# A change to a kernel

A Trainium2 kernel in raw Bass. Each change is traced through the code before it is run; then its result is given, and at the end why.

## The inputs

From the reference program:

~~~python
kernel_name = 'mk_flamingo_gated_d4_seqx_r8_b2ec23'
~~~

The reference program's inputs, by name, type and shape:

~~~text
x: float32 [16, 56, 256]
ctx_512: float32 [16, 1500, 64]
g_xattn: float32 [4]
g_ffn: float32 [4]
L0_xattn_Wq: float32 [256, 256]
L0_xattn_Wkv_expand: float32 [512, 64]
L0_xattn_Wout: float32 [256, 256]
L0_ffn_gate_w: float32 [64, 256]
L0_ffn_e_bias: float32 [64]
L0_ffn_w1: float32 [64, 128, 256]
L0_ffn_w2: float32 [64, 256, 128]
L0_ffn_shared_up_w: float32 [512, 256]
L0_ffn_shared_down_w: float32 [256, 512]
L1_xattn_Wq: float32 [2048, 256]
L1_xattn_w_kc_q: float32 [16, 128, 192]
L1_xattn_w_kc_kv: float32 [16, 128, 64]
L1_xattn_W_qr: float32 [16, 192, 64]
L1_xattn_W_kr: float32 [16, 64, 64]
L1_xattn_Wo: float32 [256, 2048]
L1_ffn_w_gate: float32 [1024, 256]
L1_ffn_w_up: float32 [1024, 256]
L1_ffn_w_down: float32 [256, 1024]
L1_ffn_ln_weight: float32 [1024]
L2_xattn_Wq: float32 [2048, 256]
L2_xattn_w_kc_q: float32 [16, 128, 192]
L2_xattn_w_kc_kv: float32 [16, 128, 64]
L2_xattn_W_qr: float32 [16, 192, 64]
L2_xattn_W_kr: float32 [16, 64, 64]
L2_xattn_Wo: float32 [256, 2048]
L2_ffn_gate_w: float32 [16, 256]
L2_ffn_w_gate: float32 [16, 176, 256]
L2_ffn_w_up: float32 [16, 176, 256]
L2_ffn_w_down: float32 [16, 256, 176]
L3_xattn_Wq: float32 [2048, 256]
L3_xattn_w_kc_q: float32 [16, 128, 192]
L3_xattn_w_kc_kv: float32 [16, 128, 64]
L3_xattn_W_qr: float32 [16, 192, 64]
L3_xattn_W_kr: float32 [16, 64, 64]
L3_xattn_Wo: float32 [256, 2048]
L3_ffn_rms_weight: float32 [256]
L3_ffn_router_w: float32 [256, 8]
L3_ffn_w_gate: float32 [8, 256, 128]
L3_ffn_w_up: float32 [8, 256, 128]
L3_ffn_w_down: float32 [8, 128, 256]
L3_ffn_sw_gate: float32 [256, 128]
L3_ffn_sw_up: float32 [256, 128]
L3_ffn_sw_down: float32 [128, 256]
~~~

## The kernel

This version passes the check below. Parts that the changes do not touch are left out, as marked.

~~~python
from itertools import count
import numpy as np
import concourse.bass as bass
from concourse import mybir
F32, F32R, BF16 = mybir.dt.float32, mybir.dt.float32r, mybir.dt.bfloat16
ALU = mybir.AluOpType
ACT = mybir.ActivationFunctionType
AX = mybir.AxisListType
P = 128
B, S, D = 16, 56, 256
T = B * S
NT = T // P
# ... lines 13 to 32 left out
FIRST = 10
# ... lines 34 to 39 left out
class Flag:
    def __init__(self, nc, name, events, after=None):
        self.sem = after.sem if after else nc.alloc_semaphore(name)
        first = after.last if after else 0
        self.value = {k: first + n + 1 for n, k in enumerate(events)}
        self.last = first + len(self.value)
    def at(self, *event):
        return self.sem, self.value[event]
# ... lines 48 to 65 left out
    def at(self, *load):
        return self.sems[self.slot[load]], self.value[load]
class Memory:
    def __init__(self, nc):
        self.nc, self.at, self.end, self.n = nc, (nc.sbuf_base + 31) // 32 * 32, nc.sbuf_usable_end, 0
    def take(self, name, shape, dt):
        size = int(np.prod(shape[1:])) * (2 if dt == BF16 else 4)
        self.n += 1
        t = self.nc.alloc_sbuf_tensor_at(f"{name}_{self.n}", list(shape), dt, offset=self.at)
# ... lines 75 to 82 left out
def constants():
    f = np.float32
    c = {}
    c["ident"] = np.eye(P, dtype=f)
# ... lines 87 to 107 left out
def fold_order(layer, nbuf):
    pairs = H // 2
    steps = [[("fload", layer, p) for p in range(max(nbuf - 1, 1))]]
    for p in range(pairs):
        ahead = [("fload", layer, p + nbuf - 1)] if nbuf > 1 and p + nbuf - 1 < pairs else []
        behind = [("fload", layer, p + 1)] if nbuf == 1 and p + 1 < pairs else []
        steps.append(ahead + [("fu", layer, p)])
        if layer == 2:
            steps.append([("fm", layer, p)] + behind)
        else:
            steps += [[("fm", layer, p)], [("fg", layer, p)], [("fa", layer, p)] + behind]
    return steps
def context_order():
    steps = []
    for b in range(B):
        first = [("cstore", b - 1)] if b > 0 else []
        first += [("cload", b + 5)] if b + 5 < B else []
        first += [("crot", b + 3)] if b + 3 < B else []
# ... lines 126 to 128 left out
        steps += [first + [("cturn", b, 0)], delta + turn, last, [("cturn", b, 1)], []]
    return steps + [[("cstore", B - 1)]]
def expert_order(blocks, side):
# ... lines 132 to 137 left out
    for k in range(len(slots) + 3):
# ... lines 139 to 149 left out
        for x in {0: (), 1: (), 2: (), 3: (0,), 4: (1, 2), 5: (3, 4, 5)}.get(k, (k,)):
# ... lines 151 to 154 left out
        for x in downs.get(k, (k - 3,) if k > steady else ()):
# ... lines 156 to 175 left out
def sparse_order(side, last):
# ... lines 177 to 195 left out
    order += [("route", 6)] + [("st", 0, a) for a in range(4)] + [("crot", 1), ("route", 7), ("disp", 0, 0), ("swrite",), ("route", 8), ("disp", 0, 1)]
# ... lines 197 to 199 left out
    for g in range(NG):
# ... lines 201 to 203 left out
        steps = [([("gsl", 0)] if g == 0 else []) + [("ups", g)] + (pick(0) if g == 0 else []), pick(q) if g > 0 else [("gturn", 0)],
                 [("comb", q - 1)] if g > 0 else [], ([("disp", g + 1, 0)] if more else []) + st(0) + (pick(1) if g == 0 else []),
                 [("downs", q), ("downs", q + 1)], (pick(q + 1) if g > 0 else []) + st(1), [("comb", q)],
                 ([("disp", g + 1, 1)] if more else []) + st(2), [("downs", q + 2), ("downs", q + 3)],
# ... lines 208 to 225 left out
    for folds, tasks in TAIL:
        for _ in range(folds):
# ... lines 228 to 231 left out
def core_order(merged):
    makes = [("make", 0, mt, 1) for mt in range(H // 2)] if merged else []
    first = [("first", 0, p) for p in range(FIRST)]
    order = [("high", 0), ("diag", 0), ("low", 0)] + makes[:1]
    for p, behind in ((0, 0), (2, 1), (4, 2), (5, 3), (7, 4), (9, 5)):
        order += first[p:{0: 2, 2: 4, 4: 5, 5: 7, 7: 9, 9: 10}[p]] + makes[behind + 1:behind + 2]
# ... lines 238 to 268 left out
        order.append(("evict", b) if b + 1 < B else ("div", b))
    return order
def core0_order():
    last = B // 2
    order = [("scores", 0), ("scores", 1), ("soft", 0), ("soft", 1), ("scores", 2), ("sum", 0)]
    for p in range(last):
        order += [("values", p - 1)] if p > 0 else []
        order += [("soft", p + 2)] if p + 2 < last else []
        order.append(("turn", p))
        order += [("scores", p + 3)] if p + 3 < last else []
        order += [("out", p - 1)] if p > 0 else []
        order += [("sum", p + 1)] if p + 1 < last else []
    return order + [("values", last - 1), ("out", last - 1)]
def bit_order(fold):
    order, fold = [("qin", 0), ("in", 0), ("qin", 1), ("in", 1), ("qin", 2)], list(fold)
    for k in range(NT + 5):
        for task, behind in (("square", 1), ("hidden", 0), ("down", 3), ("turn", 2), ("rms", 1), ("qin", -3), ("in", -2), ("apply", 4),
                             ("ynorm", 5), ("quant", 1)):
            if 0 <= k - behind < NT:
                order.append((task, k - behind))
        for _ in range(2):
            if fold:
                order += fold.pop(0)
    return order + [t for step in fold for t in step]
TAIL = [(4, [("back", 0), ("stats", 0)]), (1, [("stats", 1)]), (1, [("back", 1), ("stats", 2)]), (1, [("apply", 0), ("stats", 3)]),
        (1, [("apply", 1), ("norm", 0), ("stats", 4)]), (1, [("apply", 2), ("norm", 1), ("stats", 5)]),
        (1, [("apply", 3), ("norm", 2), ("stats", 6)]), (1, [("apply", 4), ("norm", 3)]), (1, [("make", 0, 0), ("apply", 5), ("norm", 4)]),
        (1, [("make", 1, 0), ("apply", 6), ("norm", 5)]), (1, [("make", 2, 0), ("norm", 6)]), (1, [("make", 3, 0)]),
        (3, [("make", mt, 0) for mt in range(4, H // 2)])]
SETUP = [("fm", 0), ("turn", 0), ("turn", 1), ("fa", 0), ("turn", 2), ("turn", 3), ("fm", 1), ("turn", 4), ("turn", 5), ("fa", 1), ("turn", 6)]
FOLD_LOADS = ("fload_r", "fload_m", "fload_a")
FOLD_BUFS = {1: 4, 2: 1, 3: 1}
FFN_BLOCKS = {0: NB0 - E0, 2: NB2, 3: NB3}
FFN_FREE = {0: NB0 - E0, 2: 0, 3: NB3 - E3}
SWIGLU = {0: False, 2: True, 3: True}
CORES, CORE0 = {n: core_order(n != 2) for n in (1, 2, 3)}, core0_order()
FFN = {0: sparse_order(context_order(), folding_ahead()),
       2: expert_order(NB2, fold_order(3, 1)),
       3: expert_order(NB3, [])}
FFN1_FOLD = fold_order(2, 1)
FFN1 = FFN1_FOLD[0] + bit_order(FFN1_FOLD[1:])
TURN_UNITS = [(2 * p + odd, c) for group in ((0,), (1,), (2,), (3,), (4,), (5,), (6, 7)) for c in range(2) for p in group
              for odd in range(2)]
HEADS_AT = {**{2 * h - 4 - h % 2: h for h in range(2, H - 2)}, 23: H - 2, 24: H - 1}
PRODUCTS_AHEAD, MAXIMA_AHEAD = 6, 4
def first_queries(t):
    return t == ("high", 0)
def first_maxima(n):
    return [("first", 0, p) for p in range(n)]
def behind_rope(n, ahead):
    return [t for t in CORES[n] if n != 2 or not ahead(t)]
TURN_BEHIND = {0: 2, 1: 0, 2: 2, 3: 4}
SPLIT_AT = {0: 3, 2: 1, 3: 1}
EARLY_UP = {2: 5, 3: 4}
LOGITS_BEHIND = {0: 2, 1: 0, 2: 3, 3: 6}
TURNED_NORM = {0: 1, 2: 5, 3: 8}
# ... lines 325 to 331 stand in the diff
    out = []
    for t in order:
        if t == ("up", 0, 0) and SWIGLU[f]:
            continue
        if t[0] == "up":
            out += [(*t, part) for part in range(2 if SWIGLU[f] else 1)]
        elif t[0] == "route" and f == 0 and t[1] == 5:
            out.append(("pos",))
        elif t[0] in ("disp", "gsl", "gturn", "ups", "downs"):
            out.append(t)
        elif t[0] == "norm":
            out.append(("ynorm", t[1]))
        elif t[0] == "route" and t[1] == (7 if f == 0 else 2):
            out += [("turn_gates", a) for a in range(2)]
        elif t[0] in ("fu", "fm", "fg", "fa", "cturn", "in", "ynorm"):
            out.append(t)
        elif t[0] == "turn":
            out += [(*t, a) for a in range(2)]
        elif t[0] == "down" and f == 1:
            out.append(t)
        elif t[0] == "back":
            for g in range(2):
                out.append((*t, g))
                if f == 2:
                    out += [("ynorm", i) for i in (TURNS[t[1]][g] if t[1] else ())]
            if f == 2 and t[1]:
                out += [("ynorm", i) for i in TURNS[1][2]]
    return out
def build(nc, io, out, steps=8):
    mem = Memory(nc)
    psum = nc.alloc_psum_tensor("psum", [P, 8, 512], F32)
    X = mem.take("X", [P, NT, D], F32)
    yh_at = mem.at
    YH = mem.take("YH", [P, KD, T], F32R)
    YL = mem.take("YL", [P, KD, T], F32R)
    yh_end = mem.at
    ident = mem.take("ident", [P, P], F32)
    ones_r = mem.take("ones", [P, P], F32R)
    ones = ones_r[:, :].bitcast(F32)
    exponent = mem.take("exponent", [P, NT], F32)
    gates = mem.take("gates", [P, 8], F32)
    tanh_g = mem.take("tanh_g", [P, 8], F32)
    exp_first = mem.take("exp_first", [P, 1], F32)
    unit = mem.take("w_unit", [P, 3], F32)
    v_at = mem.at
    V = mem.take("V", [P, B, NL * DC], F32)
    v_end = mem.at
    MH = mem.take("MH", [P, H // 2, D], F32R)
    mh_end = mem.at
    ML = mem.take("ML", [P, H // 2, D], F32R)
    norm_at = mem.at
    Y = mem.take("Y", [P, NT, D], F32)
    norm_end = mem.at
    stats = mem.take("stats", [P, NT, 6], F32)
    mv = mem.take("mv", [P, NT, 2], F32)
    rstd = mem.take("rstd", [P, NT], F32)
# ... lines 388 to 395 left out
    def at(where):
        mem.at = where
# ... lines 398 to 411 left out
    KH = [mem.take("KH", [P, L], F32R) for _ in range(3)]
# ... lines 413 to 418 left out
    BH = [mem.take("BH", [P, KD, DQ], F32R) for _ in range(4)]
    BL = [mem.take("BL", [P, KD, DQ], F32R) for _ in range(4)]
    terms = [mem.take("rope_term", [DQH, 4, HT], F32) for _ in range(2)]
    turned = [mem.take("turned", [DQH, 2, HT], F32) for _ in range(4)]
# ... lines 423 to 428 left out
    KL = [mem.take("KL", [P, L], F32R) for _ in range(2)]
    NE = 12
    E = [mem.take("E", [P, T], F32) for _ in range(NE - 5)]
# ... lines 432 to 441 left out
    SA = [mem.take("SA", [P, T], F32) for _ in range(2)]
# ... lines 443 to 447 left out
    E += [mem.take("E", [P, T], F32) for _ in range(3)]
# ... lines 449 to 451 left out
    E += [mem.take("E", [P, T], F32) for _ in range(2)]
# ... lines 453 to 455 left out
    EQ = [mem.take("EQ", [QT, 2, 8, DC], F32) for _ in range(3)]
    ET = [mem.take("ET", [P, T], F32) for _ in range(2)]
    nm0, sum0, rden0 = ([mem.take(n, [QT, 2, 8], F32) for _ in range(3)] for n in ("nm0", "sum0", "rden0"))
# ... lines 459 to 472 left out
    CL += [mem.take("CL", [P, H // 2, P], F32R) for _ in range(2)]
# ... lines 474 to 488 left out
    def fold_tiles(layer, depth):
        bufs = []
        for _ in range(depth):
# ... lines 492 to 505 left out
    SG = [mem.take("sg", [P, I1], F32) for _ in range(2)]
# ... lines 507 to 525 left out
    m["PB"] = [mem.take("slot_of_t", [P, T], BF16) for _ in range(2)]
    m["gs"] = [mem.take("slot_gate", [P, 4], F32) for _ in range(2)]
    m["S"] = [mem.take("S", [P, T], F32R) for _ in range(2)]
# ... lines 529 to 552 left out
    for name, d in (("R", F32), ("HF", F32), ("HH", F32R), ("HL", F32R)):
        m[name] = [mem.take(name, [P, HT], d) for _ in range(4)]
    w_at = mem.at
    assert w_at >= parts_end
    for name, d in (("WS", F32), ("WH", F32R), ("WL", F32R)):
        m[name] = [mem.take(name, [P, 512], d) for _ in range(NS0)]
# ... lines 559 to 564 left out
    m["EW"] = [mem.take("EW", [P, 512], F32) for _ in range(3 * NS0)]
    assert mem.at == after_w
    at(st_end)
    m["H2"] = [mem.take("H2", [P, 512], F32) for _ in range(2)]
    side_at = mem.at
    rot = [mem.take("ctx_rot", [P, NL, DC], F32)]
    kt = [mem.take("kt", [P, L], F32R) for _ in range(2)]
# ... lines 572 to 590 left out
    steps_of = [mem.take("key_steps", [P, (NL - CHAIN) * DC], F32) for _ in range(2)]
# ... lines 592 to 596 left out
    m["XD"] = [mem.take("XD", [P, KD, 512], F32) for _ in range(2)]
    m["YDH"], m["YDL"] = ([mem.take(n, [P, D], F32R) for _ in range(3)] for n in ("YDH", "YDL"))
    assert mem.at <= yh_end
    for f in (2, 3):
# ... lines 601 to 608 left out
        for name, d in (("WS", F32), ("WH", F32R), ("WL", F32R)):
            m[name] = [mem.take(name, [P, 768], d) for _ in range(4)]
# ... lines 611 to 613 left out
        m["R"] = [mem.take("R", [P, HT], F32) for _ in range(4)]
        assert mem.at <= norm_end
        at(base)
        m["GB"] = [mem.take("GB", [P, T], F32) for _ in range(3)]
        m["HF"] = [mem.take("HF", [P, HT], F32) for _ in range(4)]
        m["HH"], m["HL"] = ([mem.take(n, [P, HT], F32R) for _ in range(4)] for n in ("HH", "HL"))
# ... lines 620 to 643 left out
    def flag(name, events, after=None):
# ... lines 645 to 670 left out
    et_made, et_set, valued0 = (flag(n, halves) for n in ("et_made", "et_set", "valued"))
    out0_low, out0_high = flag("out0_low", halves), flag("out0_high", halves)
    small_uses = [(n, *t) for n, t in cores if t[0] in ("first", "max", "max_end", "max_spread", "total")]
# ... lines 674 to 713 left out
    picked_in, xd_set = flag("picked_in", done(FFN[0], "disp")), flag("xd_set", done(FFN[0], "disp"))
# ... lines 715 to 743 left out
    bq_turn, terms_set, turned_set = (flag("", turn_units, x) for x in (gate_made, rms_in, rms_out))
    uq_made, uq_set = (flag("", [(i,) for i in range(H)], x) for x in (up_made, sg_set))
    sq_set, ms_set, rms_set, z_set = (flag("", [(i,) for i in tiles], x) for x in (ss_set, c_set, turned_set, xq_set))
    def one(name, per=1, loads=((),), after=None):
        return Landed(nc, name, 1, [(0, x) for x in loads], per, after)
    ident_in, x_in, g_in = one("ident"), one("x"), one("vectors", 2)
# ... lines 750 to 760 left out
    ss_out = one("", after=tri_in)
    ln_in = one("", after=eb_in)
    rope_q_in = one("", after=ln_in)
    rms_in_w = one("", after=rope_q_in)
    kl_in = Landed(nc, "kl_", 2, [(b % 2, (n, b)) for n in layers for b in range(B)], 2)
    bd_in = one("bd", 2, [(n,) for n in layers])
    wraw_in = Landed(nc, "wraw", 3, [(k, (k,)) for k in range(3)])
    pb_in = Landed(nc, "", 3, [(q % 3, (q,)) for q in range(E0 // 2)], 2, after=wraw_in)
    wq_in = Landed(nc, "", 3, [(k, (k,)) for k in range(3)], after=pb_in)
    heads_in = Landed(nc, "heads", 4, [(g, (g,)) for g in range(4)], 2)
    gate_in, gs_out = one("gate_w", 1, [(f,) for f in experts]), one("gates_out", 1, [(f,) for f in (2, 3)])
    gb_in = Landed(nc, "", 3, [((n - FFN_FREE[f]) % 3, (f, n)) for f, n in per_ffn("gload")], 2, after=wq_in)
    slots_in = one("slots")
    ew_in = Landed(nc, "ew", 12, [(e % 12, (e,)) for e in range(E0)])
    ws_in = Landed(nc, "ws", 4, [(n % 4, (f, n)) for f, n in per_ffn("fetch")])
    x_stored = one("out", 4)
    def upper_free(f, use):
        kind, key = use[0], use[1:]
        if kind == "up":
            n, c, k = key
            return prod_set.at(f, n, c) if k else r_set.at(f, n, c)
        if kind == "turn_gates" or kind == "back":
            return {"turn_gates": gt_set, "back": x_back}[kind].at(f, *key)
        if kind == "ynorm":
            return yl_set.at({0: 2, 1: 4, 2: 6}[f], *key)
        if kind in ("disp", "gsl", "gturn", "ups", "downs"):
            return {"disp": xd_set, "gsl": gg_set, "gturn": gs_set, "ups": h2_set, "downs": ydl_set}[kind].at(*key)
        return {"pos": pos_free, "fu": u_set, "fm": ml_set, "fg": g_set, "fa": al_set, "cturn": kl_set, "in": xqt_set,
                "turn": hqt_set, "down": x_down}[kind].at(*key)
    upper_bank, upper_before = {}, {}
    for f, order in ((0, FFN[0]), (1, FFN1), (2, FFN[2]), (3, FFN[3])):
        uses = upper_uses(order, f)
        for m, use in enumerate(uses):
            upper_bank[f, use] = 4 + m % 4
            upper_before[f, use] = upper_free(f, uses[m - 4]) if m >= 4 else None
        for k in range(2 if f in (2, 3) else 0):
            upper_bank[f, ("up", 0, 0, k)], upper_before[f, ("up", 0, 0, k)] = 1 + k, x_out.at(f, 4 + k)
    def upper(e, f, *use):
        if upper_before[f, use] is not None:
            e.wait_ge(*upper_before[f, use])
        return upper_bank[f, use]
    def small_bank(kind, b):
        if kind == "total":
            return 0 if b < B - 1 else 1
        return 5 if b == 0 else 1
    def max_banks(kind, *t):
        return slice(5, 6) if kind == "max_end" else slice(4, 6) if t[0] == 1 else slice(6, 8)
    def product(e, o, pairs, start=True, stop=True, **kw):
        for n, (a, b) in enumerate(pairs):
            i = e.matmul(o, a, b, start=start and n == 0, stop=stop and n == len(pairs) - 1, **kw)
        return i
    def split_pairs(ah, al, bh, bl):
        return [(ah, bh), (ah, bl), (al, bh)]
    def stage_end(e, n):
        e.drain().then_inc(meet.sem, 1)
        e.wait_ge(meet.sem, 5 * n)
# ... lines 817 to 822 stand in the diff
        e.wait_ge(meet.sem, 5 * n)
    def tok(i):
        return slice(i * P, (i + 1) * P)
    half = [slice(c * HT, (c + 1) * HT) for c in range(2)]
    def turned_keys(b, g, odd, row):
        return kt[b % 2][row:row + DC, 6 * g * LP:6 * (g + 1) * LP].rearrange("p (j k l) -> p j k l", k=2, l=LP)[:, :, odd, :]
    def sp_keys(e, n, b):
        if b >= 3:
            e.wait_ge(*scored.at(n, b - 3, NL - 1))
        for odd in range(2):
            e.dma_start(KH[b % 3][odd * DC:(odd + 1) * DC, :].bitcast(F32), KT[b, 0:DC]).then_inc(kh_in.sem(n, b), 16)
    def sp_key_lows(e, n, b):
        if b >= 2:
            e.wait_ge(*scored.at(n, b - 2, NL - 1))
        for odd in range(2):
            e.dma_start(KL[b % 2][odd * DC:(odd + 1) * DC, :].bitcast(F32), KT[b, DC:P]).then_inc(kl_in.sem(n, b), 16)
    def sp_fold_part(e, part, n, p):
        src = lambda name: io[f"a{n}_{name}"][:, 2 * p:2 * p + 2]
        q, buf = p - FOLD_BUFS[n], fold_bufs[n][p % FOLD_BUFS[n]]
        if part == "fload_r" and p == 0:
            e.wait_ge(*kl_set.at(B - 1, 1))
            e.wait_ge(*v_set.at(B - 1))
            e.wait_ge(*kt_out.at(B - 2))
            e.wait_ge(*kt_out.at(B - 1))
        if part == "fload_r" and p in (2, 3):
            e.wait_ge(*gate_summed.at(NG - 4 + p))
        if q >= 0:
            e.wait_ge(*{"fload_r": fu_made, "fload_m": fm_made, "fload_a": fa_made}[part].at(n, q))
        if part == "fload_r":
            e.dma_start(buf["wr"][:, :, :], src("WrT")).then_inc(fold_r.sem(n, p), 16)
        elif part == "fload_m":
            e.dma_start(buf["wo"][:, :, :], src("WoT")).then_inc(fold_m.sem(n, p), 16)
            e.dma_start(buf["wv"][:, :, :], src("Wv")).then_inc(fold_m.sem(n, p), 16)
        else:
            e.dma_start(buf["wq"][:, :, :], src("Wq")).then_inc(fold_a.sem(n, p), 16)
            e.dma_start(buf["wc"][:, :, :, :], src("WcT")).then_inc(fold_a.sem(n, p), 16)
    def sp_fold(e, n, p):
        src = lambda name: io[f"a{n}_{name}"][:, 2 * p:2 * p + 2]
        q = p - FOLD_BUFS[n]
        buf = fold_bufs[n][p % FOLD_BUFS[n]]
        if q >= 0:
            e.wait_ge(*fu_made.at(n, q))
        e.dma_start(buf["wr"][:, :, :], src("WrT")).then_inc(fold_r.sem(n, p), 16)
        if q >= 0:
            e.wait_ge(*fm_made.at(n, q))
        e.dma_start(buf["wo"][:, :, :], src("WoT")).then_inc(fold_m.sem(n, p), 16)
        e.dma_start(buf["wv"][:, :, :], src("Wv")).then_inc(fold_m.sem(n, p), 16)
        if n == 2:
            return
        if q >= 0:
            e.wait_ge(*fa_made.at(n, q))
        e.dma_start(buf["wq"][:, :, :], src("Wq")).then_inc(fold_a.sem(n, p), 16)
        e.dma_start(buf["wc"][:, :, :, :], src("WcT")).then_inc(fold_a.sem(n, p), 16)
    def sp_attention(e, n):
        if n == 2:
            sp_keys(e, n, 0)
# ... lines 879 to 917 left out
    def gate_rows(f, x):
        if f == 3:
            return (slice(0, P // 2), x), (slice(P // 2, P), x)
        first = x * P // I2
        cut = min((first + 1) * I2 - x * P, P)
        if cut == P:
            return (slice(0, P // 2), first), (slice(P // 2, P), first)
        return (slice(0, cut), first), (slice(cut, P), first + 1)
# ... lines 926 to 1015 left out
    def sync_program(e):
        e.dma_start(ident[:, :], io["ident"]).then_inc(ident_in.sem(), 16)
# ... lines 1018 to 1037 left out
    def pe_turn(e, r, i, bank):
        e.wait_ge(*y_set.at(r, i) if r < 8 else z_set.at(i))
        for kd in range(KD):
            t = e.transpose(psum[:, bank, kd * P:(kd + 1) * P], Y[:, i, kd * P:(kd + 1) * P], ident[:, :])
        t.then_inc(y_turned.sem, 1)
    def pe_fold(e, f, kind, n, p):
        bank = upper(e, f, kind, n, p)
# ... lines 1045 to 1100 left out
                            rows, o = slice(32 * r, 32 * r + 16), kd * P + odd * DC
                            t = e.matmul(psum[:, r, o:o + DC], Wq0[rows, 2 * n + odd, kd * P:(kd + 1) * P], Wk0[rows, 2 * n + odd, :],
                                         start=True, stop=True)
                            if kd == KD - 1 and odd == 1:
                                t.then_inc(fa_made.sem, 1)
    def make_queries(e, n, mt, c, bank):
        pairs, x = [], half[c] if n == 0 else MADE[c]
        for kd in range(KD):
            o = slice(mt * P, (mt + 1) * P)
            pairs += split_pairs(AH[:, kd, o], AL[:, kd, o], YH[:, kd, x], YL[:, kd, x])
        product(e, psum[:, bank, 0:x.stop - x.start], pairs).then_inc(q_made.sem, 1)
    def pe_make_ahead(e, f, mt):
        n = f + 1
        if mt == 0:
            e.wait_ge(*yl_set.at({0: 2, 2: 6}[f], 2))
        e.wait_ge(*al_set.at(n, mt))
        if mt >= 2:
            e.wait_ge(*q_set.at(n, mt - 2, 0))
        make_queries(e, n, mt, 0, 2 * (mt % 2))
    def pe_queries(e):
        e.wait_ge(*v0_in.at())
        for c in range(2):
            for b in range(8 * c, 8 * c + 8):
                t = e.transpose(psum[0:DC, c, (b % 8) * S:(b % 8 + 1) * S], V0[:, b, :], ident[0:S, 0:S])
            t.then_inc(k0_turned.sem, 1)
        for m in range(H):
            if m in (5, 6):
                e.wait_ge(*k0_set.at(m - 5))
            if m >= 7:
                e.wait_ge(*q_set.at(0, (m - 7) // 2, (m - 7) % 2))
            make_queries(e, 0, m // 2, m % 2, (m + 2) % 7)
            if m == 9:
                e.wait_ge(*part_set.at())
                e.matmul(psum[:, 7, 0:3], ones, part[:, :], start=True, stop=True).then_inc(part_summed.sem, 1)
    def pe_rope_queries(e):
        def head_weights(h):
            if h % 4 == 0:
                e.wait_ge(*heads_in.at(h // 4))
            if h > 0:
                e.wait_ge(*bl_set.at(h - 1))
            for kd in range(KD):
                t = e.matmul(psum[:, 0, kd * DQ:(kd + 1) * DQ], Wq2[h // 8][:, h % 8, kd * P:(kd + 1) * P], Wc2[:, h, :],
                             start=True, stop=True)
            t.then_inc(bq_made.sem, 1)
        def turn(u):
            h, c = TURN_UNITS[u]
            if c == 0:
                e.wait_ge(*bl_set.at(h))
            if u >= 2:
                e.wait_ge(*terms_set.at(u - 2))
            for part in range(2):
                bank, o = 1 + 2 * (u % 2) + part, slice(part * DQH, (part + 1) * DQH)
                pairs = []
                for kd in range(KD):
                    pairs += split_pairs(BH[h % 4][:, kd, o], BL[h % 4][:, kd, o], YH[:, kd, half[c]], YL[:, kd, half[c]])
                t = product(e, psum[0:DQH, bank, 0:HT], pairs)
            t.then_inc(bq_turn.sem, 1)
# ... lines 1158 to 1166 stand in the diff
                                 turned[(u - 1 + odd) % 4][:, part, :], start=part == 0, stop=part == 1)
            t.then_inc(uq_made.sem, 1)
        head_weights(0)
        head_weights(1)
        for u in range(2 * H + 2):
            if u < 2 * H:
                turn(u)
            if u in HEADS_AT:
                head_weights(HEADS_AT[u])
            if u == 2 * H:
                e.wait_ge(*bl_set.at(H - 1))
                e.wait_ge(*terms_set.at(2 * H - 2))
                pe_core(e, 2, first_maxima(1))
                e.wait_ge(*terms_set.at(2 * H - 1))
                e.wait_ge(*uq_set.at(12))
                pe_core(e, 2, first_maxima(3)[1:])
            if u >= 2 and u % 2 == 1:
                to_keys(u - 2)
        pe_core(e, 2, first_maxima(PRODUCTS_AHEAD)[3:])
    def pe_core0(e):
        e.wait_ge(*q_set.at(0, H // 2 - 1, 1))
        e.wait_ge(*v2_set.at())
        e.wait_ge(*mask0_set.at())
        for kind, p in CORE0:
            if kind == "scores":
                for odd in range(2):
                    bank = 2 * (p % 2) + odd
                    if p >= 2:
                        pe_busy(e, 4, 6 if (p, odd) == (2, 0) else 0)
                        e.wait_ge(*sub0_set.at(p - 2, odd))
                    e.matmul(psum[0:QT, bank, 0:HT], ident_b[0:QT, 0:QT], mt0[:, :], start=True, stop=False, skip_group_check=True)
                for t in range(4):
                    for k in range(2):
                        for odd in range(2):
                            bank, b, o = 2 * (p % 2) + odd, 2 * p + k, (2 * t + k) * S
                            rows = slice(odd * DC, (odd + 1) * DC)
                            i = e.matmul(psum[0:QT, bank, o:o + S], Q0[rows, b, 2 * t:2 * t + 2, :].rearrange("p m s -> p (m s)"), K0[rows, b, :],
                                         start=False, stop=(t, k) == (3, 1), skip_group_check=True)
                i.then_inc(scored0.sem, 1)
            elif kind == "turn":
                pe_busy(e, 4, 16 if p == 0 else 0)
                for odd in range(2):
                    e.wait_ge(*norm0_set.at(p, odd))
                    if p >= 1:
                        e.wait_ge(*et_set.at(p - 1, odd))
                    for t in range(4):
                        i = e.transpose(psum[:, 4 + odd, t * QT:(t + 1) * QT],
                                        EQ[p % 3][:, odd, 2 * t:2 * t + 2, :].rearrange("p b l -> p (b l)"), ident[0:QT, 0:QT])
                    i.then_inc(et_made.sem, 1)
            elif kind == "values":
                if p == B // 2 - 3:
                    e.wait_ge(*sub0_set.at(p + 1, 0))
                    pe_busy(e, 0, 18)
                for odd in range(2):
                    e.wait_ge(*et_set.at(p, odd))
                    if p >= 1:
# ... lines 1223 to 1232 left out
    def pe_ends(e, b, c, bank, first):
        return e.matmul(psum[:, bank, 0:CW], QD[b % 2][:, :], KH[b % 3][:, c * CW:(c + 1) * CW], start=first, stop=True,
# ... lines 1235 to 1244 left out
    def pe_core(e, n, tasks):
# ... lines 1246 to 1249 left out
        for kind, b, *t in tasks:
# ... lines 1251 to 1254 left out
            elif kind == "first":
# ... lines 1256 to 1259 left out
                if p >= 3:
                    pe_busy(e, 6, 14 if (n, p) == (2, FIRST - 1) else 0)
# ... lines 1262 to 1301 left out
            elif kind == "max_spread":
# ... lines 1303 to 1305 left out
                pe_busy(e, 6, 14 if (n, b) == (2, 0) else 0)
                e.wait_ge(*nm_set.at(n, b))
                for c in range(2):
                    i = e.matmul(psum[c * DC:(c + 1) * DC, bank, 0:P], nm[:, b % 2, c * DC:(c + 1) * DC], ident[:, :], start=True, stop=True)
# ... lines 1310 to 1351 left out
                i.then_inc(valued.sem, 1)
            elif kind == "total":
                bank = small_bank(kind, b)
                e.wait_ge(*exp_set.at(n, min(b + 1, B - 1), NL - 2))
                if (n, b) == (1, 0):
                    e.wait_ge(*constant.at())
                terms = [SA[b % 2]]
                if b < B - 1:
                    e.wait_ge(*sum_set.at(n, b, NL - 1))
                else:
                    e.wait_ge(*sum_set.at(n, b, LAST_ADDED))
                    e.wait_ge(*own_sum_set.at(n, b))
                    terms.append(SB)
                for x in terms:
                    for c in range(2):
                        i = e.matmul(psum[c * DC:(c + 1) * DC, bank, 0:HT], ones[0:LP, 0:DC], x[0:LP, half[c]],
                                     start=x is terms[0], stop=x is terms[-1])
                i.then_inc(small_made.sem, 1)
    def pe_project(e, n):
        behind = TURN_BEHIND[n]
        for i in range(NT + LOGITS_BEHIND[n]):
            if i < NT:
                e.wait_ge(*low_flag(n, i).at(n, i))
                if i >= 3:
                    e.wait_ge(*x_out.at(n, i - 3))
                pairs = []
                for m in range(H // 2):
                    pairs += split_pairs(CH[i % 3][:, m, :], CL[i % 3][:, m, :], MH[:, m, :], ML[:, m, :])
                product(e, psum[:, i % 3, 0:D], pairs).then_inc(projected.sem, 1)
            if behind and 0 <= i - behind < NT:
                pe_project_turn(e, n, i - behind)
            if n in (2, 3) and i >= LOGITS_BEHIND[n]:
                pe_logits(e, n, i - LOGITS_BEHIND[n])
            if n in (2, 3) and i - behind == EARLY_UP[n]:
                e.wait_ge(*yl_set.at(TURNED_NORM[n], 3))
                pe_up(e, n, 0, 0)
    def pe_project_turn(e, n, i):
        r = TURNED_NORM[n]
        if i >= 4:
            e.wait_ge(*yl_set.at(r, i - 4))
        pe_busy(e, 4 + i % 4, BUSY_AT_TURN.get((n, i), 0))
        pe_turn(e, r, i, 4 + i % 4)
    def pe_logits(e, f, i):
        m, n_exp = ffn[f], {2: E2, 3: E3}[f]
        if i == 0:
            e.wait_ge(*gate_w_set.at(f))
        if i >= 4:
            pe_busy(e, 4 + (i - 1) % 4, BUSY_AT_LOGITS[f])
        e.wait_ge(*yl_set.at(TURNED_NORM[f], i))
        pairs = []
        for kd in range(KD):
            pairs += split_pairs(YH[:, kd, tok(i)], YL[:, kd, tok(i)], m["GH"][:, kd, :], m["GL"][:, kd, :])
        t = product(e, psum[:, 3, i * n_exp:(i + 1) * n_exp], pairs)
        if i == NT - 1:
            t.then_inc(logits_made.sem, 1)
    def pe_up(e, f, n, c):
        m, k = ffn[f], n % 4
# ... lines 1409 to 1414 stand in the diff
                o = slice(s * D + kd * P, s * D + (kd + 1) * P)
                pairs += split_pairs(m["WH"][k][:, o], m["WL"][k][:, o], YH[:, kd, half[c]], YL[:, kd, half[c]])
            product(e, psum[:, bank, 0:HT], pairs).then_inc(up_out.sem, 1)
    def pe_experts(e, f):
        m, blocks, swiglu = ffn[f], FFN_BLOCKS[f], SWIGLU[f]
        n_exp = {0: E0, 2: E2, 3: E3}[f]
        if f == 0:
            e.wait_ge(*gate_w_set.at(f))
        for kind, *t in FFN[f]:
            if kind == "up":
                if not swiglu or t != [0, 0]:
                    pe_up(e, f, *t)
            elif kind == "down":
                n, c = t
                k, u, off = n % 4, (2 * n + c) % 4, (768 if swiglu else 512) - D
                e.wait_ge(*hl_set.at(f, n, c))
                for mt in range(KD):
                    o = slice(off + mt * P, off + (mt + 1) * P)
                    if (n, mt, c) == ((0, 0, 0) if f == 0 else (0, 1, 1)):
                        e.wait_ge(*(logits_act.at(0) if f == 0 else logits_dve.at(f)))
                    i = product(e, psum[:, mt * 2 + c, 0:HT], split_pairs(m["WH"][k][:, o], m["WL"][k][:, o], m["HH"][u][:, :], m["HL"][u][:, :]),
                                start=n == 0, stop=n == blocks - 1 and f != 0)
                i.then_inc(downed.sem, 1)
            elif kind == "logits":
                c, = t
                pairs = []
                for kd in range(KD):
                    pairs += split_pairs(m["GH"][:, kd, :], m["GL"][:, kd, :], YH[:, kd, half[c]], YL[:, kd, half[c]])
                product(e, psum[0:E0, 2 + c, 0:HT], pairs).then_inc(lt_made.sem, 1)
            elif kind == "route" and f == 0 and t[0] == 0:
                e.wait_ge(*lt_set.at(1))
                for i in tiles:
                    p = e.transpose(psum[:, 1, i * E0:(i + 1) * E0], m["LT"][:, tok(i)], ident[0:E0, 0:E0])
                p.then_inc(logits_made.sem, 1)
            elif kind == "disp":
                g, kd = t
                bank = upper(e, f, kind, g, kd)
                if (g, kd) == (0, 0):
                    e.wait_ge(*tokens_low.at(NT - 1))
                    pe_busy(e, bank, 14)
                for i in tiles:
                    if kd == 0 and i % 2 == 0:
                        e.wait_ge(*st_set.at(g, i // 2))
                    for k, y in enumerate((m["YtH"], m["YtL"])):
                        p = e.matmul(psum[:, bank, :], y[:, i, kd * P:(kd + 1) * P], m["ST"][g % 2][:, i, :], start=(i, k) == (0, 0),
                                     stop=(i, k) == (NT - 1, 1))
                p.then_inc(picked_in.sem, 1)
            elif kind == "gsl":
                g, = t
                bank = upper(e, f, kind, g)
                if g == 0:
                    e.wait_ge(*w4_set.at())
                product(e, psum[0:16, bank, :], [(m["W4"][:, i, 4 * g:4 * g + 4, :].rearrange("p q k -> p (q k)"), m["ST"][g % 2][:, i, :])
                                                 for i in tiles]).then_inc(gate_summed.sem, 1)
            elif kind == "gturn":
                g, = t
                bank = upper(e, f, kind, g)
                e.wait_ge(*gg_set.at(g))
                for x in range(4):
                    p = e.transpose(psum[:, bank, 16 * x:16 * x + 16], m["GG"][:, x * P:(x + 1) * P], ident[0:16, 0:16])
                p.then_inc(gate_turned.sem, 1)
            elif kind == "ups":
                g, = t
                bank = upper(e, f, kind, g)
                e.wait_ge(*xd_set.at(g, 0))
                e.wait_ge(*xd_set.at(g, 1))
                for k in range(8):
                    x, cols = 8 * g + k, slice(k * CAP0, (k + 1) * CAP0)
                    e.wait_ge(*ew_in.at(x))
                    p = product(e, psum[:, bank, cols], [(m["EW"][x % 12][:, kd * P:(kd + 1) * P], m["XD"][g % 2][:, kd, cols]) for kd in range(KD)])
                p.then_inc(risen.sem, 1)
            elif kind == "downs":
                q, = t
                bank = upper(e, f, kind, q)
                e.wait_ge(*h2_set.at(q // 4))
                for odd in range(2):
                    x = 2 * q + odd
                    p = e.matmul(psum[odd * CAP0:(odd + 1) * CAP0, bank, 0:D], m["H2"][q // 4 % 2][:, x % 8 * CAP0:(x % 8 + 1) * CAP0],
                                 m["EW"][x % 12][:, D:2 * D], start=True, stop=True)
                p.then_inc(sunk.sem, 1)
            elif kind == "comb":
                q, = t
                e.wait_ge(*ydl_set.at(q))
                e.wait_ge(*s_set.at(q))
                for c in range(2):
                    for mt in range(KD):
                        for y in (m["YDH"], m["YDL"]):
                            p = e.matmul(psum[:, mt * 2 + c, 0:HT], y[q % 3][:, mt * P:(mt + 1) * P], m["S"][q % 3][:, half[c]], start=False,
                                         stop=q == E0 // 2 - 1 and y is m["YDL"])
                    p.then_inc(combined.sem, 1)
            elif kind == "route" and f == 0 and t[0] == 5:
                bank = upper(e, f, "pos")
                e.wait_ge(*mask_set.at())
                for i in tiles:
                    p = product(e, psum[:, bank, i * E0:(i + 1) * E0],
                                [(m["trib"][:, :], m["mb"][:, i, :])] + [(m["onesb"][:, :], m["mb"][:, j, :]) for j in range(i)])
                p.then_inc(pos_made.sem, 1)
            elif kind == "route" and t[0] == (7 if f == 0 else 2):
                for a, group in enumerate((range(0, 4), range(4, NT))):
                    bank = upper(e, f, "turn_gates", a)
                    e.wait_ge(*(slot_of_set.at() if f == 0 else w_set.at(f)))
                    for i in group:
                        rows, src = (E0, m["pos"][:, i, :]) if f == 0 else (n_exp, m["w"][:, i, :])
                        p = e.transpose(psum[0:rows, bank, (i - 4 * a) * P:(i - 4 * a + 1) * P], src, ident[:, :])
                    p.then_inc(gt_turned.sem, 1)
# ... lines 1520 to 1531 stand in the diff
                pe_back(e, f, t[0])
            elif kind == "norm":
                bank = upper(e, f, "ynorm", t[0])
                pe_busy(e, bank, BUSY_AT_NORM.get((2, t[0]), 0))
                pe_turn(e, 2, t[0], bank)
            elif kind == "make":
                pe_make_ahead(e, f, t[0])
    def pe_back(e, f, c):
        for g, group in enumerate(BACK[c]):
            bank = upper(e, f, "back", c, g)
            if f == 2 and g == 0:
                pe_busy(e, bank, 5)
            e.wait_ge(*ot_set.at(f, c))
            for k, i in enumerate(group):
                for m in range(KD):
                    t = e.transpose(psum[:, bank, k * D + m * P:k * D + (m + 1) * P], ffn[f]["OT"][:, m, tok(i)], ident[:, :])
            t.then_inc(ot_turned.sem, 1)
            if f == 2 and c == 1:
                for i in TURNS[1][g]:
                    bank = upper(e, f, "ynorm", i)
                    pe_busy(e, bank, BUSY_AT_NORM.get((6, i), 0))
                    pe_turn(e, 6, i, bank)
        if f == 2 and c == 1:
            for mt in range(4):
                pe_make_ahead(e, f, mt)
            for i in TURNS[1][2]:
                pe_turn(e, 6, i, upper(e, f, "ynorm", i))
    def pe_bits(e):
        for kind, *t in FFN1:
            if kind == "in":
                i, = t
                bank = upper(e, 1, kind, i)
                e.wait_ge(*xq_set.at(i))
                for kd in range(KD):
                    p = e.transpose(psum[:, bank, kd * P:(kd + 1) * P], Y[:, i, kd * P:(kd + 1) * P], ident[:, :])
                p.then_inc(x_turned.sem, 1)
            elif kind == "hidden":
                i, = t
                e.wait_ge(*xqt_set.at(i))
                for which, W, made, free in ((0, Wg, gate_made, sg_set), (1, Wu, up_made, h_set)):
                    if i == 0:
                        e.wait_ge(*wq_in.at(which))
                    else:
                        e.wait_ge(*free.at(i - 1))
                    for s in range(2):
                        p = product(e, psum[:, 2 * which + s, :], [(XT[:, kd, tok(i)], W[:, kd, s * 512:(s + 1) * 512]) for kd in range(KD)])
                    p.then_inc(made.sem, 1)
            elif kind == "turn":
                i, = t
                for a in range(2):
                    bank = upper(e, 1, kind, i, a)
                    pe_busy(e, bank, 16 if (i, a) == (NT - 1, 0) else 0)
                    e.wait_ge(*hq_set.at(i))
                    for k in range(4):
                        p = e.transpose(psum[:, bank, k * P:(k + 1) * P], Hb[:, i, (4 * a + k) * P:(4 * a + k + 1) * P], ident[:, :])
                    p.then_inc(h_turned.sem, 1)
            elif kind == "down":
                i, = t
                bank = upper(e, 1, kind, i)
# ... lines 1591 to 1594 left out
            elif kind == "ynorm":
                bank = upper(e, 1, kind, t[0])
                pe_busy(e, bank, 10 if t[0] == NT - 1 else 0)
# ... lines 1598 to 1630 left out
        bank = upper_bank[f, (kind, n, p)]
# ... lines 1632 to 1730 left out
    def act_core(e, n, tasks):
# ... lines 1732 to 1734 left out
        for kind, b, *t in tasks:
# ... lines 1736 to 1738 left out
            elif kind == "first" and t[0] == 0 and not made:
                act_exp_first(e)
            elif kind == "high":
# ... lines 1742 to 1745 left out
                raw, high, _ = query_parts(b)
# ... lines 1747 to 1797 left out
    def act_project(e, n):
# ... lines 1799 to 1801 left out
        behind = TURN_BEHIND[n]
        for i in range(NT + behind if behind else NT):
# ... lines 1804 to 1809 left out
            if behind and i >= behind:
                act_project_turn(e, n, i - behind)
# ... lines 1812 to 1850 left out
    def act_experts(e, f):
        m, free, swiglu = ffn[f], FFN_FREE[f], SWIGLU[f]
        for kind, *t in FFN[f]:
# ... lines 1854 to 1883 left out
            elif kind == "disp":
# ... lines 1885 to 2094 left out
                e.tensor_scalar(m["S"][q % 3][:, :], m["PB"][q % 3][:, :], m["slots"][:, CAP0:CAP0 + 1], None,
                                ALU.is_equal).then_inc(s_set.sem, 1)
# ... lines 2097 to 2136 left out
    def gpsimd_program(e):
# ... lines 2138 to 2142 left out
        for n in range(4):
            if n == 2:
                for u in range(2 * H):
# ... lines 2146 to 2150 left out
                    e.tensor_tensor(tu[:, 1, :], tm[:, 2, :], tm[:, 3, :], ALU.add).then_inc(turned_set.sem, 1)
# ... lines 2152 to 2210 left out
    def dve_rope_queries(e):
# ... lines 2212 to 2218 left out
        for u in range(2 * H):
            e.wait_ge(*bq_turn.at(u))
            if u >= 2:
                e.wait_ge(*turned_set.at(u - 2))
# ... lines 2223 to 2231 left out
    def dve_queries(e):
        e.tensor_copy(ident_b[:, :], ident[:, :]).then_inc(*dve_own.up())
# ... lines 2234 to 2270 left out
    def dve_first(e, n, p):
        e.wait_ge(*small_made.at(n, "first", 0, p))
# ... lines 2273 to 2277 left out
    def dve_core(e, n):
# ... lines 2279 to 2281 left out
        for kind, b, *t in behind_rope(n, lambda t: t in first_maxima(MAXIMA_AHEAD)):
            if kind in ("max", "max_end", "total"):
                e.wait_ge(*small_made.at(n, kind, b, *t))
            if kind == "first":
# ... lines 2286 to 2290 left out
            elif kind == "max_total":
                e.wait_ge(*(small_free.at(n, "max_end", b, 2) if b > 0 else small_free.at(n, "first", b, FIRST - 1)))
# ... lines 2293 to 2338 left out
    def dve_project(e, n):
        r, behind = 1 + 2 * n, TURN_BEHIND[n]
        if not low_by_pool(n, 1):
            low_part(e, n, 1)
        for i in range(NT + behind + 1 if behind else NT):
# ... lines 2344 to 2351 left out
            if n != 3 and behind and 0 <= i - behind < NT:
                dve_turn(e, r, i - behind, 4 + (i - behind) % 4)
# ... lines 2354 to 2742 left out
~~~

## The check

Each version is built for the chip and then run in the instruction-level simulator with its race detector on. The run must end, and the outputs must be finite and agree with the reference within bounds. A version can fail by a data race, a semaphore race, a deadlock, NaN or inf, wrong values, a read of memory that it has not written, or a refusal by the build. The simulator fills memory that was never written with NaN and refuses most reads of bytes that still belong to an earlier tile.

## Change 1, to the kernel above

~~~diff
--- before.py
+++ after.py
@@ -325,7 +325,8 @@
 MADE = (slice(0, 3 * P), slice(3 * P, T))
 BACK = {0: ((0, 1), (2,)), 1: ((3, 4), (5, 6))}
 TURNS = {0: (), 1: ((0, 1, 2), (3, 4), (5, 6))}
-BUSY_AT_TURN = {(0, 6): 10, (3, 3): 13, (3, 4): 4, (3, 5): 4, (3, 6): 4}
+BUSY_AT_TURN = {(0, 6): 10, (3, 0): 12, (3, 3): 13, (3, 4): 4, (3, 5): 4, (3, 6): 4}
+BUSY_AT_KEYS = {(1, 0): (14, 20), (6, 1): (0, 12), (9, 1): (0, 12)}
 BUSY_AT_NORM = {(2, 0): 4, (2, 1): 4, (2, 2): 2, (6, 0): 4, (6, 1): 4, (6, 2): 8, (6, 3): 6}
 BUSY_AT_LOGITS = {2: 3, 3: 4}
 def upper_uses(order, f):
@@ -817,6 +818,9 @@
     def pe_busy(e, bank, n):
         for _ in range(n):
             e.matmul(psum[:, bank, 0:P], ident[:, :], ident[:, :], start=True, stop=True)
+    def pe_busy_beside(e, bank, first, n):
+        for _ in range(n):
+            e.matmul(psum[:, bank, first:first + 64], ident[:, :], ident[:, 0:64], start=True, stop=True)
     def pe_stage_end(e, n, bank, busy):
         e.drain().then_inc(meet.sem, 1)
         pe_busy(e, bank, busy)
@@ -1158,9 +1162,10 @@
         def to_keys(u):
             pair, k = TURN_UNITS[u][0] // 2, u // 2
             bank = 5 + min(k, 14) % 3
-            e.wait_ge(*turned_set.at(u))
             if k >= 3:
                 e.wait_ge(*uq_set.at(k - 3 if k < 15 else 14))
+            pe_busy(e, bank, 7 if k == 15 else 0)
+            e.wait_ge(*turned_set.at(u))
             for part in range(2):
                 for odd in range(2):
                     t = e.matmul(psum[odd * DC:(odd + 1) * DC, bank, 0:HT], U2[:, 2 * pair + odd, part, :],
@@ -1409,6 +1414,8 @@
         if c == 0:
             e.wait_ge(*wl_set.at(f, n))
         for s in range(2 if SWIGLU[f] else 1):
+            if (f, n, c, s) == (2, 3, 0, 0):
+                pe_busy_beside(e, 0, 448, 16)
             bank = upper(e, f, "up", n, c, s)
             pairs = []
             for kd in range(KD):
@@ -1520,12 +1527,15 @@
             elif kind == "cturn":
                 b, g = t
                 bank = upper(e, f, kind, b, g)
+                ahead, behind = BUSY_AT_KEYS.get((b, g), (0, 0))
+                pe_busy_beside(e, bank, 4 * P - 64, ahead)
                 e.wait_ge(*steps_set.at(b))
                 for j in range(3):
                     x = 6 * g + 2 * j
                     src = V[0:LP, b, x * DC:(x + 2) * DC] if x < CHAIN else steps_of[b % 2][0:LP, (x - CHAIN) * DC:(x - CHAIN + 2) * DC]
                     p = e.transpose(psum[:, bank, j * LP:(j + 1) * LP], src, ident[0:LP, 0:LP])
                 p.then_inc(v_turned.sem, 1)
+                pe_busy_beside(e, bank, 4 * P - 64, behind)
             elif kind in ("fu", "fm", "fg", "fa"):
                 pe_fold(e, f, kind, *t)
             elif kind == "back":
~~~

### Trace

1. Hunks in diff order:
   - `BUSY_AT_TURN` gains `(3, 0): 12`, which is 12 filler matmuls in bank 4. `BUSY_AT_KEYS` is new.
   - `pe_busy_beside` writes 64 columns of a bank from `ident`, with `start=True`.
   - `to_keys` moves the `turned_set` wait behind the `uq_set` wait and adds 7 fillers at k=15.
   - `pe_up` adds 16 fillers in bank 0, columns 448 to 511, at (2,3,0,0).
   - `cturn` adds fillers in its upper bank, columns 448 to 511, before the `steps_set` wait and after the `v_turned` increment.

2. `(3, 0): 12`. `TURN_BEHIND[3]` is 4, so i=0 is turned after projections 0 to 4. `if i >= 4` takes no wait there, and the fillers write `4 + i % 4`, bank 4. Could a maxima reader from the core still hold bank 4? PE's own stream passed `exp_set` for the last batch in `total`, and exponentials of a batch follow its maxima. The printed dependence makes an old reader unlikely, though its lines are left out.

3. New operands. `psum[:, bank, first:first + 64]` is [128,64] fp32. The stationary `ident[:, :]` is [128,128], and the moving `ident[:, 0:64]` is [128,64]. Column 448+64 = 512 ends exactly at the bank. `ident` is loaded at the start and is already used by `pe_busy`. Shapes and engine are legal.

4. `to_keys`. For k=0 there is no uq wait, the filler count is 0, and the turned wait follows. For k=8, bank 5+8%3=7 waits `uq_set.at(5)`, the previous bank 7 use. For k=15, `min(15,14)%3=2` gives bank 7, last used by k=14, and the wait is `uq_set.at(14)`. Do the 7 fillers precede that release? No: they stand after `e.wait_ge(*uq_set.at(k - 3 if k < 15 else 14))`. The matmuls still follow `turned_set.at(u)`, so the swap of the waits loses no protection.

5. `pe_up` at (2,3,0,0). The fillers use bank 0 before `upper`, whose banks for this use are 4 to 7. Bank 0 belongs to `down` with c=0, mt=0: `psum[:, mt * 2 + c, 0:HT]`, `start=n == 0`. HT is 896/2 = 448, so the bytes are disjoint. However, the Trainium skill (PSUM) says a `first_mm` matmul clears the written bits of the whole 2 KiB bank over the quadrants it writes. All 128 partitions are written here. If `down` (0,0) has already been issued, its next matmul with `start=False` overwrites the partial sum. Has it? `("up", 3, 0)` is the seventh slot if slots run over c inside n, but the lines of `expert_order` that place ups and downs are left out. The choice of column 448 fits a live accumulator but does not prove one. This stays a possible fault.

6. `cturn`, fillers ahead. `upper` first waits for the use four places earlier, so its reader is done. The fillers write columns 448 to 511. The transposes then write `j * LP` for j = 0 to 2, at most 384 columns because `ident[0:LP, 0:LP]` bounds LP by 128. No partial sum is open. The ahead part closes on `upper_before`.

7. `cturn`, fillers behind. At (1,0) the order on PE is: the third transpose, `p.then_inc(v_turned.sem, 1)`, then 20 matmuls into the same bank. At (6,1) and (9,1) there are 12. A reader of the bank, on the way to `kl_set`, is released by `v_turned`. Does anything hold it until the fillers end? They carry no increment, and `v_turned` is raised by the transpose before them. The only release known in the other direction, `kl_set`, guards the use four places later.

8. Are disjoint columns enough for step 7? The Trainium skill (PSUM) says a TensorE write and a ScalarE or VectorE read in one bank and quadrant collide even at disjoint columns, raising `PSUM_COLLISION`, and it demands guarding by bank and quadrant. GpSimd cannot read PSUM, so the reader is one of those two engines. The filler output covers all four quadrants, so the reader's partitions cannot avoid it. The written-bit clearing does no harm here, since transposed data stays in place.

9. Two other visible fillers keep to free banks: `pe_core0` waits `sub0_set.at(p + 1, 0)` before `pe_busy(e, 0, 18)`, and `pe_project_turn` waits `yl_set` for i ≥ 4. The fillers of step 7 are the first printed ones placed after the increment that hands their bank away.

10. Ranking. Step 7 comes first: the unordered bank sharing follows from printed lines, and layer 0's context work runs before f=2. Step 5 comes second and depends on an unseen order. The waits added or moved give no cycle. The forecast is a PSUM bank conflict between the trailing `cturn` fillers and the reader released by `v_turned`. The doubt is whether the detector judges by bank or by bytes.

Verdict before the run: it fails with a data race (chance of passing: 38 in 100).

### Result

The version failed with a data race.

~~~text
PsumBankConflict: PSUM bank conflict (core 0): Activation READ(psum) and the earlier PE WRITE(psum) both use PSUM bank 5, partitions 0-31, and nothing orders them: the earlier instruction is PE instruction #925 and engine Activation is only synchronized with PE instructions through #915.
Prior Instruction I-2538 :  PE Matmult out=[dt.float32@psum_set+3008:[[4096, 128], [1, 64]]] in=[dt.float32@ident_4_52_set:[[128, 128], [1, 64]], dt.float32@ident_4_52_set:[[128, 128], [1, 128]]] start_tensor_calc=True stop_tensor_calc=True tile_size=(128, 128) tile_position=(0, 0) 
Current Instruction I-16876 : ACT Activation wait:S[et_made]>=19 out=[dt.float32r@kt_219_267_set:[[1500, 64], [250, 3], [1, 125]]] in=[dt.float32@psum_set+2560:[[4096, 64], [1, 375]], 0, 1, 0] func=ActivationFunctionType.Copy 
~~~

## Trying a fix

Steps 7 and 8 found this fault: PE #925 is a trailing `cturn` filler (3008 = 5 * 512 + 448), while the Activation read is ordered only through #915. The last filler must carry `v_turned`. Step 5's `pe_up` fillers likely threaten an open sum, so they move into their own bank.

~~~diff
--- before.py
+++ after.py
@@ -819,7 +819,8 @@
         for _ in range(n):
             e.matmul(psum[:, bank, 0:P], ident[:, :], ident[:, :], start=True, stop=True)
-    def pe_busy_beside(e, bank, first, n):
+    def pe_busy_beside(e, bank, first, n, last=None):
         for _ in range(n):
-            e.matmul(psum[:, bank, first:first + 64], ident[:, :], ident[:, 0:64], start=True, stop=True)
+            last = e.matmul(psum[:, bank, first:first + 64], ident[:, :], ident[:, 0:64], start=True, stop=True)
+        return last
     def pe_stage_end(e, n, bank, busy):
         e.drain().then_inc(meet.sem, 1)
@@ -1415,7 +1416,7 @@
             e.wait_ge(*wl_set.at(f, n))
         for s in range(2 if SWIGLU[f] else 1):
+            bank = upper(e, f, "up", n, c, s)
             if (f, n, c, s) == (2, 3, 0, 0):
-                pe_busy_beside(e, 0, 448, 16)
-            bank = upper(e, f, "up", n, c, s)
+                pe_busy_beside(e, bank, 448, 16)
             pairs = []
             for kd in range(KD):
@@ -1535,6 +1536,5 @@
                     src = V[0:LP, b, x * DC:(x + 2) * DC] if x < CHAIN else steps_of[b % 2][0:LP, (x - CHAIN) * DC:(x - CHAIN + 2) * DC]
                     p = e.transpose(psum[:, bank, j * LP:(j + 1) * LP], src, ident[0:LP, 0:LP])
-                p.then_inc(v_turned.sem, 1)
-                pe_busy_beside(e, bank, 4 * P - 64, behind)
+                pe_busy_beside(e, bank, 4 * P - 64, behind, p).then_inc(v_turned.sem, 1)
             elif kind in ("fu", "fm", "fg", "fa"):
                 pe_fold(e, f, kind, *t)
~~~

Each `cturn` still raises `v_turned` exactly once: on the last trailing filler, or on the last transpose when `behind` is 0. Its reader then follows every write to the bank. The `pe_up` fillers follow the `upper` wait and precede a product with `start=True`, so no sum is open in their bank. No wait, count or space is added. The remaining risk is the added turn fillers in bank 4, whose previous readers stand in left-out lines. Chance of passing: 88 in 100.

The patched version passed the check.

The run confirms that the patched version passes the check; it was not run on a chip. The patch cures the fault: the last `cturn` filler now carries `v_turned`. It gives up the overlap of the trailing fillers with the Activation read, and the `pe_up` fillers now follow the `upper` wait. That `pe_up` hunk guessed at left-out `expert_order` lines and was not tested alone, so the bank 0 danger remains unproven.

## Why change 1 failed

The rule that decides the case is the one of step 8, from the Trainium skill (PSUM): two engines have to be ordered by bank and quadrant, not by address, so separate columns do not help.

Before the change the last transpose was the last write to the bank in a `cturn`, and it carried `v_turned`. The wait in `upper` kept the next write to that bank behind its reader.

A chip would be harmed whenever the two overlap: a TensorE write against a ScalarE read in one bank and quadrant raises `PSUM_COLLISION` and mostly corrupts the read.

The trace in hindsight. The verdict before the run was right. Steps 7 and 8 decided it, and both hold. Step 7 left the reader unnamed; the message names it as an Activation copy into `kt`. The doubt in step 10 is settled: the detector judged by bank and partitions, not bytes. Step 9 surveyed only two fillers; `pe_stage_end` also puts `pe_busy` after an increment, and its callers are left out. Step 2 rests partly on left-out lines. Step 5's possible second fault, bank 0 at (2, 3, 0, 0), was not shown by the failing run. The patched version moves those fillers to the bank that `upper` returns, so its pass does not show whether bank 0 held an open sum.

To carry over. When filler matmuls are added to keep TensorE busy, check that none follows the increment that releases its PSUM bank to another engine without first waiting until that engine is done with the bank; separate columns of that bank give no protection in the same quadrant.
